# A change to a kernel

A Trainium2 kernel in Tile for eight cores. Each change is traced through the code before it is run; then its result is given, and at the end why.

## The inputs

From the reference program:

~~~python
kernel_name = 'mk_perceiver_d1_seqx_r2_171e0f'
~~~

The reference program's inputs, by name, type and shape, before any split over the cores:

~~~text
x: bfloat16 [16, 64, 512]
ctx_1024: bfloat16 [16, 1601, 512]
L0_xattn_Wq: bfloat16 [512, 512]
L0_xattn_Wk: bfloat16 [512, 512]
L0_xattn_Wv: bfloat16 [512, 512]
L0_xattn_Wp: bfloat16 [512, 512]
L0_xattn_bp: bfloat16 [512]
L0_attn_Wq: bfloat16 [512, 512]
L0_attn_bq: bfloat16 [512]
L0_attn_Wk: bfloat16 [512, 512]
L0_attn_bk: bfloat16 [512]
L0_attn_Wv: bfloat16 [512, 512]
L0_attn_bv: bfloat16 [512]
L0_attn_Wo: bfloat16 [512, 512]
L0_attn_bo: bfloat16 [512]
L0_ffn_W_fc: bfloat16 [2048, 512]
L0_ffn_W_proj: bfloat16 [512, 2048]
~~~

## The kernel

This version passes the check below.

~~~python
from fractions import Fraction
import ml_dtypes
import numpy as np
import concourse.bass as bass
from concourse import mybir
from concourse.kernels.custom_comms.operand import DstId, remote_transfer
from concourse.libnrt import CoreAddress, get_dma_mask_from_physical, logical_to_physical_core_id
from concourse.masks import make_identity
B3 = ("core_a", "core_b", "hbm")
BF = mybir.dt.bfloat16
F32 = mybir.dt.float32
AF = mybir.ActivationFunctionType
OP = mybir.AluOpType
NH, HD, D, NQ, NK, NB = 16, 32, 512, 64, 1601, 2
FF = 2048
EPS = 1e-5
SC = HD ** -0.5
SUM_RANGE = 1e13
def input_shard_spec():
    return {"x": (B3, None, None), "ctx_1024": (B3, None, None)}
def lif_thresholds(beta=Fraction(9, 10), thr=Fraction(1), steps=5):
    pieces = [(None, None, Fraction(0), Fraction(0), 0)]
    for _ in range(steps):
        new = []
        for lo, hi, a, c, n in pieces:
            cuts = [lo]
            if a > 0:
                t = (thr - c) / a
                if (lo is None or t > lo) and (hi is None or t < hi):
                    cuts.append(t)
            cuts.append(hi)
            for l, h in zip(cuts, cuts[1:]):
                fired = (a > 0 and l is not None and a * l + c >= thr) or (a == 0 and c > thr)
                a2, c2 = beta * a + 1, beta * c - (thr if fired else 0)
                t = (thr - c2) / a2
                if (l is None or t > l) and (h is None or t < h):
                    new.append((l, t, a2, c2, n))
                    new.append((t, h, a2, c2, n + 1))
                else:
                    new.append((l, h, a2, c2, n + (l is not None and a2 * l + c2 >= thr)))
        pieces = new
    out = []
    for (_, h, _, _, n), (l, _, _, _, m) in zip(pieces, pieces[1:]):
        assert h == l and m >= n
        out += [float(h)] * (m - n)
    assert len(out) == steps and pieces[0][4] == 0
    return out
def tables():
    bf = ml_dtypes.bfloat16
    bias = -(2.0 ** np.linspace(-4.0, -0.3, NH))[:, None] * np.arange(NQ)[None, :]
    E = np.repeat(np.exp(bias).reshape(2, 2, 4, NQ).transpose(1, 3, 0, 2).reshape(128, 8)[:, :, None], HD, axis=2).astype(bf)
    ind = np.zeros((4, 128), bf)
    ali = np.zeros((4, 4, 2, NQ), bf)
    for half in range(2):
        a = np.stack([np.stack([bias[4 * (2 * gh + half) + r] for gh in range(2)]) for r in range(4)]) / SC
        hi = a.astype(bf)
        ali[half], ali[2 + half] = hi, (a - hi.astype(np.float64)).astype(bf)
        ind[half, half * 64:half * 64 + 64] = ind[2 + half, half * 64:half * 64 + 64] = 1
    sel = np.zeros((128, 2, NQ), bf)
    for r in range(4):
        for gh in range(2):
            sel[32 * r + gh, gh, :] = 1
    return {"E": E, "ind": ind, "ali": ali, "sel": sel}
def kernel(tc, ins, outs):
    nc = tc.nc
    PS = bass.MemoryType.PSUM
    x, ctx = ins["x"], ins["ctx_1024"]
    cf = ctx.rearrange("b s d -> (b s) d")
    xf = x.rearrange("b s d -> (b s) d")
    taus = lif_thresholds()
    consts = tables()
    with (
        tc.tile_pool(name="w", bufs=1) as wp,
        tc.tile_pool(name="work", bufs=1) as wk,
        tc.tile_pool(name="pt", bufs=3) as ptp,
        tc.tile_pool(name="pm", bufs=3, space=PS) as pm,
        tc.tile_pool(name="pa", bufs=1, space=PS) as pa,
    ):
        nc.scalar.preload_act_table_set("natural_log_exp_and_others")
        def wload(name, shape=(128, 4, 512)):
            return wp.tile(list(shape), BF, name=name)
        yT = wload("yT", (128, 4, NB * NK + 14))
        ytail = wload("ytail", (128, 4, 16))
        x_all = wload("x_all", (128, 512))
        x_row = wload("x_row", (128, 2, 512))
        Wk, Wv, Wq, Wp = (wload(n) for n in ("Wk", "Wv", "Wq", "Wp"))
        aq, ak, av, ao = (wload(n) for n in ("aqT", "akT", "avT", "aoT"))
        fc = wload("fcT", (128, 4, FF))
        pj = wload("pjT", (128, 16, 512))
        bor, bvE = wload("bor", (64, 512)), wload("bvE", (128, 8, HD))
        bq, bk = (wload(n, (128, 4)) for n in ("bq", "bk"))
        E, ind, ali, sel = (wload(n, c.shape) for n, c in consts.items())
        def natural(w):
            return w.rearrange("(k p) e -> p k e", p=128)
        def tr(out, in_):
            nc.sync.dma_start_transpose(out=out, in_=in_)
        def ytr(a, b):
            tr(yT[:, :, a:b], cf[a:b, :])
        wk_in = natural(ins["L0_xattn_Wk"])
        nc.scalar.dma_start(out=Wk[:, :, 0:256], in_=wk_in[:, :, 0:256])
        ytr(0, 256)
        nc.scalar.dma_start(out=Wk[:, :, 256:512], in_=wk_in[:, :, 256:512])
        ytr(256, 512)
        nc.scalar.dma_start(out=x_all[:], in_=xf)
        nc.scalar.dma_start(out=Wv[:], in_=natural(ins["L0_xattn_Wv"]))
        ytr(512, 1024)
        nc.scalar.dma_start(out=Wq[:], in_=natural(ins["L0_xattn_Wq"]))
        for a, b in ((1024, 1616), (1616, 2128), (2128, 2640), (2640, 3200)):
            ytr(a, b)
        tr(ytail[:], cf[3186:3202, :])
        nc.gpsimd.tensor_copy(yT[:, :, 3200:3202], ytail[:, :, 14:16])
        nc.sync.dma_start(out=Wp[:], in_=natural(ins["L0_xattn_Wp"]))
        nc.sync.dma_start(out=x_row[0:64], in_=x.rearrange("b s d -> s b d"))
        for b in range(2):
            nc.sync.dma_start(out=x_row[64:128, b, :], in_=ins["L0_xattn_bp"][:].partition_broadcast(64))
        nc.sync.dma_start(out=bor[:], in_=ins["L0_attn_bo"][:].partition_broadcast(64))
        for t, (n, c) in zip((E, ind, ali, sel), consts.items()):
            nc.sync.dma_start(out=t[:], in_=nc.inline_tensor(c, name="tbl_" + n)[:])
        with nc.allow_non_contiguous_dma(reason="small bias columns"):
            for t, n in ((bq, "bq"), (bk, "bk")):
                nc.sync.dma_start(out=t[:], in_=ins["L0_attn_" + n].rearrange("(k p) -> p k", p=128))
        for h in range(2):
            for a in range(2):
                c0 = (2 * a + h) * 128
                nc.sync.dma_start(out=bvE[h * 64:(h + 1) * 64, a * 4:(a + 1) * 4, :],
                                  in_=ins["L0_attn_bv"][c0:c0 + 128].partition_broadcast(64).rearrange("p (r d) -> p r d", r=4))
        nc.gpsimd.tensor_mul(bvE[:], bvE[:], E[:])
        for t, n in ((aq, "Wq"), (ak, "Wk"), (av, "Wv"), (ao, "Wo")):
            tr(t[:], ins["L0_attn_" + n][:, :])
        for i in range(4):
            tr(fc[:, :, i * 512:(i + 1) * 512], ins["L0_ffn_W_fc"][i * 512:(i + 1) * 512, :])
        for i in range(4):
            tr(pj[:, i * 4:(i + 1) * 4, :], ins["L0_ffn_W_proj"][:, i * 512:(i + 1) * 512])
        ident = wload("ident", (128, 128))
        make_identity(nc, ident[:])
        twice = wload("twice", (128, 64))
        for h in range(2):
            nc.gpsimd.tensor_copy(twice[h * 64:(h + 1) * 64, :], ident[h * 64:(h + 1) * 64, h * 64:(h + 1) * 64])
        ones = wload("ones", (128, 32))
        nc.gpsimd.memset(ones[:], 1.0)
        epsc = wp.tile([128, 1], F32, name="epsc")
        nc.gpsimd.memset(epsc[:], EPS)
        negm = wload("negm", (128, 4, 32))
        nc.gpsimd.memset(negm[:], 0.0)
        def mm(shape, dtype=F32, tag="mm"):
            return pm.tile(list(shape), dtype, tag=tag, name=tag)
        turn = [""]
        def wtile(shape, dtype, tag):
            tag = tag + turn[0]
            return wk.tile(list(shape), dtype, tag=tag, name=tag)
        def ln_apply_T(X, mv, n, tag, then=lambda: None):
            rs = wtile([n, 2], F32, "rs")
            nc.scalar.activation(rs[:, 0:1], mv[:, 1:2], AF.Ln, bias=epsc[:n, :])
            nc.scalar.activation(rs[:, 1:2], rs[:, 0:1], AF.Exp, scale=-0.5)
            xn = wtile([n, 512], BF, "xn" + tag)
            for c in range(2):
                nc.vector.tensor_scalar(xn[:, c * 256:(c + 1) * 256], X[c], mv[:, 0:1], rs[:, 1:2], OP.subtract, OP.mult)
            then()
            yield
            tp = mm([128, 4, n], BF)
            for k in range(4):
                nc.tensor.transpose(tp[:, k, :], xn[:, k * 128:(k + 1) * 128], ident[:n, :n])
            xT = wtile([128, 4, n], BF, "xT" + tag)
            nc.vector.tensor_copy(xT[:], tp[:])
            return xT
        def recip(out, in_, tag):
            l = wtile([128, 256], F32, tag)
            nc.scalar.activation(l[:], in_, AF.Ln)
            nc.scalar.activation(out, l[:], AF.Exp, scale=-1.0)
        KT = wload("KT", (128, 4, NK))
        V = wload("V", (128, 13, 512))
        QT = wload("QT", (128, 4, 128))
        res = wload("res", (128, 2, 256))
        def kproj(b, c):
            k0 = b * NK + c * 512
            k1 = min(k0 + 512, (b + 1) * NK)
            parts = [(k0, k1)] if b or c else [(0, 256), (256, 512)]
            for g2 in ((0, 1), (2, 3)):
                for a, e in parts:
                    for g in g2:
                        p = mm([128, 512])
                        for k in range(4):
                            nc.tensor.matmul(p[:, :e - a], lhsT=Wk[:, k, g * 128:(g + 1) * 128], rhs=yT[:, k, a:e], start=k == 0, stop=k == 3)
                        (nc.scalar.copy if g == 3 else nc.vector.tensor_copy)(KT[:, g, a - b * NK:e - b * NK], p[:, :e - a])
                        yield
        def vproj(b, t):
            k0 = b * NK + t * 128
            n = min(128, (b + 1) * NK - k0)
            p = mm([128, 512])
            for k in range(4):
                nc.tensor.matmul(p[:n, :], lhsT=yT[:, k, k0:k0 + n], rhs=Wv[:, k, :], start=k == 0, stop=k == 3)
            (nc.scalar.copy if t % 2 else nc.vector.tensor_copy)(V[:n, t, :], p[:n, :])
        def scores(b, ts):
            sc = pa.tile([128, 4, 512], F32, tag="sc", name="sc")
            for i, t in enumerate(ts):
                k0 = t * 128
                n = min(128, NK - k0)
                for g in range(4):
                    for r in range(4):
                        nc.tensor.matmul(sc[:n, r, i * 256 + g * 64:i * 256 + g * 64 + 64], lhsT=KT[r * 32:(r + 1) * 32, g, k0:k0 + n],
                                         rhs=QT[r * 32:(r + 1) * 32, g, b * 64:(b + 1) * 64], start=True, stop=True, tile_position=(r * 32, 0))
            n = min(128, NK - ts[0] * 128)
            pt = ptp.tile([128, 4, 512], BF, tag="pt", name="pt")
            w = 256 * len(ts)
            nc.scalar.activation(pt[:n, :, :w], sc[:n, :, :w], AF.Exp, scale=SC)
            if len(ts) == 1:
                return pt, pt
            ps = ptp.tile([128, 4, 256], BF, tag="ps", name="ps")
            nc.vector.tensor_add(ps[:], pt[:, :, 0:256], pt[:, :, 256:512])
            return pt, ps
        def pv(b, ts, pts, acc):
            pt, ps = pts
            for i, t in enumerate(ts):
                n = min(128, NK - t * 128)
                last = t == 12
                for g in range(4):
                    for r in range(4):
                        h = 4 * g + r
                        nc.tensor.matmul(acc[r * 32:(r + 1) * 32, g * 64:(g + 1) * 64], lhsT=V[:n, t, h * 32:(h + 1) * 32],
                                         rhs=pt[:n, r, i * 256 + g * 64:i * 256 + (g + 1) * 64], start=t == 0 and g == 0, stop=last,
                                         tile_position=(0, r * 32), skip_group_check=True)
            for r in range(4):
                nc.tensor.matmul(acc[r * 32:(r + 1) * 32, 256:512], lhsT=ones[:n, :], rhs=ps[:n, r, 0:256],
                                 start=False, stop=last, tile_position=(0, r * 32), skip_group_check=True)
        accs, fill, flag_value = {}, [], []
        bad = wp.tile([128, 1], BF, name="bad")
        nc.gpsimd.memset(bad[:], 0.0)
        flag = wp.tile([1, 1], mybir.dt.int32, name="flag")
        def xattn(b):
            pend = None
            for c in range(7):
                ts = [2 * c, 2 * c + 1] if c < 6 else [12]
                if b == 0 and c < 2:
                    yield from kproj(0, c)
                elif c % 2 == 0 and (b or c > 2):
                    yield from kproj(b, c // 2)
                if b == 0 and c == 0:
                    pro = prologue()
                    for t in range(4):
                        next(pro, None)
                        vproj(b, t)
                elif b or c > 1:
                    for t in ts:
                        vproj(b, t)
                        yield
                pt = scores(b, ts)
                if pend:
                    if b not in accs:
                        accs[b] = pa.tile([128, 512], F32, tag="acc", name="acc")
                    pv(b, *pend, accs[b])
                yield c == 6 or None
                pend = (ts, pt)
            pv(b, *pend, accs[b])
            yield
        def xattn_max(b):
            nm = wtile([64, 4, 32], BF, "nm")
            nc.vector.memset(nm[:], 0.0)
            part = wtile([64, 4], F32, "part")
            for g in range(4):
                for r in range(4):
                    for j in range(4):
                        w = min(512, NK - j * 512)
                        p = mm([64, 512])
                        nc.tensor.matmul(p[:, :w], lhsT=QT[r * 32:(r + 1) * 32, g, b * 64:(b + 1) * 64], rhs=KT[r * 32:(r + 1) * 32, g, j * 512:j * 512 + w],
                                         start=True, stop=True, tile_position=(r * 32, 0))
                        nc.vector.tensor_reduce(part[:, j:j + 1], p[:, :w], mybir.AxisListType.X, OP.max)
                    nc.vector.tensor_reduce(nm[:, r, g:g + 1], part[:], mybir.AxisListType.X, OP.max, negate=True)
            mp = mm([128, 64], BF)
            nc.tensor.transpose(mp[:], nm[:].rearrange("q r c -> q (r c)"), ident[:64, :64])
            mT = wtile([128, 64], BF, "nmT")
            nc.vector.tensor_copy(mT[:], mp[:])
            qb, mb = (wtile([128, 4, 4, 64], BF, n) for n in ("qb", "mb"))
            nc.vector.memset(qb[:], 0.0)
            for r in range(4):
                nc.vector.tensor_copy(qb[r * 32:(r + 1) * 32, :, r, :], QT[r * 32:(r + 1) * 32, :, b * 64:(b + 1) * 64])
            nc.vector.tensor_tensor(mb[:], ident[:].rearrange("p (r c) -> p c r", r=4)[:, 0:4, :].unsqueeze(3).to_broadcast([128, 4, 4, 64]),
                                    mT[:].unsqueeze(1).unsqueeze(1).to_broadcast([128, 4, 4, 64]), OP.mult)
            one = wtile([128, 128], BF, "one")
            nc.vector.memset(one[:], 1.0)
            sums = pa.tile([128, 512], F32, tag="acc", name="acc")
            vals = [mm([128, 2, 256]) for _ in range(2)]
            for c in range(7):
                ts = [2 * c, 2 * c + 1] if c < 6 else [12]
                sc = pa.tile([128, 4, 512], F32, tag="sc", name="sc")
                for i, t in enumerate(ts):
                    n = min(128, NK - t * 128)
                    for g in range(4):
                        out = sc[:n, g, i * 256:(i + 1) * 256]
                        nc.tensor.matmul(out, lhsT=KT[:, g, t * 128:t * 128 + n], rhs=qb[:, g, :, :].rearrange("p r q -> p (r q)"), start=True, stop=False)
                        nc.tensor.matmul(out, lhsT=one[:, :n], rhs=mb[:, g, :, :].rearrange("p r q -> p (r q)"), start=False, stop=True)
                pt = ptp.tile([128, 4, 512], BF, tag="pt", name="pt")
                w = 256 * len(ts)
                nc.scalar.activation(pt[:n, :, :w], sc[:n, :, :w], AF.Exp, scale=SC)
                for i, t in enumerate(ts):
                    for g in range(4):
                        nc.tensor.matmul(vals[g // 2][:, g % 2, :], lhsT=V[:n, t, g * 128:(g + 1) * 128], rhs=pt[:n, g, i * 256:(i + 1) * 256],
                                         start=t == 0 and g % 2 == 0, stop=t == 12, skip_group_check=True)
                    for r in range(4):
                        nc.tensor.matmul(sums[r * 32:(r + 1) * 32, 256:512], lhsT=ones[:n, :], rhs=pt[:n, :, i * 256 + r * 64:i * 256 + (r + 1) * 64],
                                         start=t == 0, stop=t == 12, tile_position=(0, r * 32), skip_group_check=True)
            acc = wtile([128, 512], F32, "accs")
            nc.vector.tensor_copy(acc[:, 256:512], sums[:, 256:512])
            for r in range(4):
                for g in range(4):
                    nc.vector.tensor_copy(acc[r * 32:(r + 1) * 32, g * 64:(g + 1) * 64], vals[g // 2][r * 32:(r + 1) * 32, g % 2, r * 64:(r + 1) * 64])
            accs[b] = acc
        def prologue():
            st = wtile([128, 6], F32, "st")
            nc.vector.bn_stats(st[:], x_all[:])
            mv = wtile([128, 2], F32, "mv")
            nc.vector.bn_aggr(mv[:], st[:])
            xT = yield from ln_apply_T([x_all[:, 0:256], x_all[:, 256:512]], mv, 128, "a")
            yield
            p = mm([128, 4, 128])
            for g in range(4):
                for k in range(4):
                    nc.tensor.matmul(p[:, g, :], lhsT=Wq[:, k, g * 128:(g + 1) * 128], rhs=xT[:, k, :], start=k == 0, stop=k == 3)
            nc.vector.tensor_copy(QT[:], p[:])
            yield
        def two_banks(n, w):
            t = pa.tile([128, 4, 512], F32, tag="sc", name="sc")
            return [t[:n, i, 0:w] for i in range(2)]
        def out_proj(aT, W, add, split, banks=None):
            w = 512 // split
            X = banks or [mm([64, w])[:] for _ in range(split)]
            st = wtile([64, split, 6], F32, "st2")
            for c in range(split):
                nc.tensor.matmul(X[c], lhsT=twice[:], rhs=add[:, c * w:(c + 1) * w], start=True, stop=False)
            yield
            for c in range(split):
                for g in range(4):
                    nc.tensor.matmul(X[c], lhsT=aT[:, g, :], rhs=W[:, g, c * w:(c + 1) * w], start=False, stop=g == 3)
                nc.vector.bn_stats(st[:, c, :], X[c])
            mv = wtile([64, 2], F32, "mv2")
            nc.vector.bn_aggr(mv[:], st[:].rearrange("p a b -> p (a b)"))
            return [X[c * split // 2][:, c * 256 % w:c * 256 % w + 256] for c in range(2)] + X, mv
        def v4(ap):
            return ap.rearrange("p (g q) -> p g q", g=4)
        def tail(b, redo=False):
            acc = accs[b]
            aT = wtile([128, 4, 64], BF, "aT")
            rec = wtile([128, 256], F32, "rec")
            recip(rec[:], acc[:, 256:512], "lns")
            nc.vector.tensor_tensor(aT[:], v4(acc[:, 0:256]), v4(rec[:]), OP.mult)
            if not redo:
                ext = wtile([128, 2], F32, "ext")
                nc.vector.tensor_reduce(ext[:, 0:1], acc[:, 256:512], mybir.AxisListType.X, OP.max)
                nc.vector.tensor_reduce(ext[:, 1:2], acc[:, 256:512], mybir.AxisListType.X, OP.min)
                nc.vector.scalar_tensor_tensor(bad[:], ext[:, 0:1], SUM_RANGE, bad[:], OP.is_gt, OP.add)
                nc.vector.scalar_tensor_tensor(bad[:], ext[:, 1:2], 1.0 / SUM_RANGE, bad[:], OP.is_lt, OP.add)
            x1, mv = yield from out_proj(aT, Wp, x_row[:, b, :], 1, two_banks(64, 512)[:1] if b else None)
            x1s = wtile([64, 512], F32, "x1s")
            xhl = wtile([128, 512], BF, "xhl")
            n1 = yield from ln_apply_T(x1, mv, 64, "b", lambda: nc.scalar.copy(x1s[:], x1[2]))
            nc.gpsimd.tensor_add(x1s[:], x1s[:], bor[:])
            nc.gpsimd.tensor_copy(xhl[0:64, :], x1s[:])
            nc.gpsimd.tensor_sub(xhl[64:128, :], x1s[:], xhl[0:64, :])
            yield
            qk = []
            for w, bias, nm in ((aq, bq, "q2"), (ak, bk, "k2")):
                p = mm([128, 4, 64])
                for g in range(4):
                    for k in range(4):
                        nc.tensor.matmul(p[:, g, :], lhsT=w[:, k, g * 128:(g + 1) * 128], rhs=n1[:, k, :], start=k == 0, stop=k == 3)
                t = wtile([128, 4, 64], BF, nm)
                nc.vector.tensor_tensor(t[:], p[:], bias[:].unsqueeze(2).to_broadcast([128, 4, 64]), OP.add)
                qk.append(t)
            yield
            sq = pa.tile([128, 4, 512], F32, tag="sc", name="sc")
            for r in range(4):
                nc.tensor.matmul(sq[:, r, 0:128], lhsT=ind[:], rhs=ali[:, r, :, :], start=True, stop=False, skip_group_check=True)
            for g in range(4):
                for r in range(4):
                    h0 = (g % 2) * 64
                    nc.tensor.matmul(sq[h0:h0 + 64, r, (g // 2) * 64:(g // 2) * 64 + 64], lhsT=qk[0][r * 32:(r + 1) * 32, g, :], rhs=qk[1][r * 32:(r + 1) * 32, g, :],
                                     start=False, stop=True, tile_position=(r * 32, h0), skip_group_check=True)
            nc.vector.tensor_reduce(negm[:, :, 0:2], sq[:, :, 0:128].rearrange("p r (c k) -> p r c k", c=2), mybir.AxisListType.X, OP.max, negate=True)
            p = mm([128, 256])
            for k in range(4):
                for b2 in range(2):
                    nc.tensor.matmul(p[b2 * 64:(b2 + 1) * 64, :], lhsT=n1[:, k, :], rhs=av[:, k, :].rearrange("p (a b e) -> p b a e", a=2, b=2)[:, b2],
                                     start=k == 0, stop=k == 3, tile_position=(0, b2 * 64), skip_group_check=True)
            v2, v2f = wtile([128, 8, HD], BF, "v2"), wtile([128, 8, HD], F32, "v2f")
            nc.vector.tensor_tensor(v2f[:], p[:].rearrange("p (h d) -> p h d", h=8), E[:], OP.mult)
            nc.gpsimd.tensor_add(v2[:], v2f[:], bvE[:])
            yield
            mp = mm([128, 128], BF)
            nc.tensor.transpose(mp[:], negm[:].rearrange("p r c -> p (r c)"), ident[:])
            mT = wtile([128, 128], BF, "mT")
            nc.vector.tensor_copy(mT[:], mp[:])
            if b and not redo:
                nbad = mm([1, 1])
                nc.tensor.matmul(nbad[:], lhsT=bad[:], rhs=ones[:, 0:1], start=True, stop=True)
                nc.vector.tensor_copy(flag[:], nbad[:])
            sc = pa.tile([128, 4, 512], F32, tag="sc", name="sc")
            hs = [(a, b2, r) for a in range(2) for b2 in range(2) for r in range(4)]
            for a, b2, r in hs:
                nc.tensor.matmul(sc[b2 * 64:(b2 + 1) * 64, r, a * 64:(a + 1) * 64], lhsT=qk[1][r * 32:(r + 1) * 32, 2 * a + b2, :], rhs=qk[0][r * 32:(r + 1) * 32, 2 * a + b2, :],
                                 start=a == 0, stop=False, tile_position=(r * 32, b2 * 64), skip_group_check=True)
            for a, b2, r in hs:
                nc.tensor.matmul(sc[b2 * 64:(b2 + 1) * 64, r, a * 64:(a + 1) * 64], lhsT=sel[r * 32:(r + 1) * 32, a, :], rhs=mT[r * 32:(r + 1) * 32, b2 * 64:(b2 + 1) * 64],
                                 start=False, stop=True, tile_position=(r * 32, b2 * 64), skip_group_check=True)
            p2 = wtile([128, 4, 128], BF, "p2")
            nc.scalar.activation(p2[:], sc[:, :, 0:128], AF.Exp, scale=SC)
            yield
            o = pa.tile([128, 4, 512], F32, tag="sc", name="sc")
            for bank, lhs in ((2, E), (0, v2)):
                for a, b2, r in hs:
                    nc.tensor.matmul(o[r * 32:(r + 1) * 32, bank + b2, a * 64:(a + 1) * 64], lhsT=lhs[b2 * 64:(b2 + 1) * 64, a * 4 + r, :], rhs=p2[b2 * 64:(b2 + 1) * 64, r, a * 64:(a + 1) * 64],
                                     start=True, stop=True, tile_position=(b2 * 64, r * 32), skip_group_check=True)
            oT = wtile([128, 4, 64], BF, "oT")
            rec = wtile([128, 2, 128], F32, "rec2")
            ln2 = wtile([128, 2, 128], F32, "ln2")
            nc.scalar.activation(ln2[:], o[:, 2:4, 0:128], AF.Ln)
            nc.scalar.activation(rec[:], ln2[:], AF.Exp, scale=-1.0)
            nc.vector.tensor_tensor(oT[:].rearrange("p (a b) q -> p b a q", a=2), o[:, 0:2, 0:128].rearrange("p b (a q) -> p b a q", a=2),
                                    rec[:].rearrange("p b (a q) -> p b a q", a=2), OP.mult)
            x2, mv = yield from out_proj(oT, ao, xhl[:], b + 1)
            x5 = wtile([128, 256], F32, "x5")
            for c in range(2):
                nc.scalar.mul(x5[c * 64:(c + 1) * 64, :], x2[c], 5.0 if b else 1.0)
            n2 = yield from ln_apply_T(x2, mv, 64, "c")
            yield
            hT = wtile([128, 16, 64], BF, "hT")
            ys, y0 = [], []
            def ffn1(f4):
                p = mm([128, 4, 64])
                for f in range(4):
                    ff = f4 * 4 + f
                    for k in range(4):
                        nc.tensor.matmul(p[:, f, :], lhsT=fc[:, k, ff * 128:(ff + 1) * 128], rhs=n2[:, k, :], start=k == 0, stop=k == 3)
                rl = wtile([128, 4, 64], F32, "rl" + "ab"[f4 % 2])
                nc.scalar.activation(rl[:], p[:], AF.Relu)
                nc.vector.tensor_tensor(hT[:, f4 * 4:(f4 + 1) * 4, :], rl[:], p[:], OP.mult)
            def ffn2(f4):
                if f4 == 0:
                    if b == 0:
                        y0.append(mm([128, 256]))
                        ys.extend([y0[0][:, c * 128:(c + 1) * 128] for c in range(2)])
                    else:
                        ys.extend([two_banks(128, 128)[0], pa.tile([128, 128], F32, tag="acc", name="acc")[:]])
                for c, y in enumerate(ys):
                    for f in range(f4 * 4, f4 * 4 + 4):
                        for hf in range(2):
                            c0 = hf * 256 + c * 128
                            nc.tensor.matmul(y[hf * 64:(hf + 1) * 64, :], lhsT=hT[:, f, :], rhs=pj[:, f, c0:c0 + 128], start=f == 0 and (b or c) == b, stop=f == 15,
                                             tile_position=(0, hf * 64), skip_group_check=True)
            order = [(ffn1, 0), (ffn1, 1), (ffn1, 2), (ffn2, 0), (ffn2, 1), (ffn2, 2)]
            order.insert(3 if b else 6, (ffn1, 3))
            for stage, f4 in order:
                stage(f4)
                yield
            ffn2(3)
            if b == 0:
                ysb = wtile([128, 256], F32, "ysb")
                nc.scalar.copy(ysb[:], y0[0][:])
                for tau in taus:
                    spk = wtile([128, 256], F32, "spk")
                    nc.gpsimd.tensor_scalar(spk[:], ysb[:], tau, 0.2, OP.is_gt, OP.mult)
                    nc.gpsimd.tensor_add(res[:, b, :] if tau == taus[-1] else x5[:], x5[:], spk[:])
            else:
                for tau in taus:
                    for c, y in enumerate(ys):
                        xs = x5[:, c * 128:(c + 1) * 128]
                        nc.vector.scalar_tensor_tensor(xs, y, tau, xs, OP.is_gt, OP.add)
                nc.scalar.mul(res[:, b, 0:128], x5[:, 0:128], 0.2)
                nc.vector.tensor_scalar(res[:, b, 128:256], x5[:, 128:256], 0.2, None, OP.mult)
            yield
        warm = wload("warm", (128, 512))
        nc.vector.memset(warm[:], 0.0)
        every = wload("every", (128, 8, 512))
        nc.gpsimd.memset(every[:], 0.0)
        of = outs[0].rearrange("(r b) s (h c) -> h s r b c", b=2, h=2)
        def send(cc, b):
            slot = cc.sems[b]
            cs = slice(b * 256, (b + 1) * 256)
            for arm in tc.SwitchCoreId([mybir.EngineType.Pool], n=128):
                rank = arm.logical % 8
                phys = [logical_to_physical_core_id(arm.logical - rank + r, arm.node_id_4) for r in range(8)]
                if rank == 0:
                    nc.gpsimd.tensor_copy(every[:, 0, cs], res[:, b, :])
                    if b == 0:
                        cc.wait_entry_barrier(synchronizes=[every[:, 1:8, :]])
                    n = sum(get_dma_mask_from_physical(p, phys[0]).bit_count() for p in phys[1:])
                    cc.wait_inc(slot, n, acquire=[every[:, 1:8, cs]])
                else:
                    to = CoreAddress.from_physical(phys[0])
                    cc.remote_dma_fused([remote_transfer(
                        dst_ids=[DstId(rid=to.rid, pnc=to.pnc)], dma_engine_mask=get_dma_mask_from_physical(phys[rank], phys[0]),
                        remote_sem=slot.sem, src=res[:, b, :], dst=every[:, rank, cs])])
        def store(b):
            for h in range(2):
                nc.sync.dma_start(out=of[h, :, :, b, :], in_=every[h * 64:(h + 1) * 64, :, b * 256:(b + 1) * 256])
        PE = {mybir.EngineType.PE}
        with tc.manual_schedule(engines=PE):
            pw = mm([128, 512])
            for _ in range(8):
                nc.tensor.matmul(pw[:], lhsT=warm[:, 0:128], rhs=warm[:], start=True, stop=True)
            u0, u1 = xattn(0), xattn(1)
            for mark in u0:
                if mark:
                    break
            next(u1)
            next(u0)
            t0, t1 = tail(0), tail(1)
            def step(t, k):
                turn[0] = k
                more = next(t, False) is None
                turn[0] = ""
                return more
            for i, mark in enumerate(u1, 1):
                for _ in range([1, 4, 9, 10, 11, 13, 22, 24, 28].count(i)):
                    step(t0, "0")
                if mark:
                    break
            def play(seq):
                for k in seq:
                    if k in "01":
                        step((t0, t1)[int(k)], k)
                    elif k == "v":
                        flag_value.append(nc.values_load(flag[0:1, 0:1], min_val=0, max_val=512))
                    elif k == "e":
                        next(u1)
                    elif k == "f":
                        fill.append(pa.tile([128, 512], F32, tag="acc", name="acc"))
                        warmup(1)
                    else:
                        warmup(int(k[1:]))
            def warmup(n):
                for i in range(n):
                    nc.tensor.matmul(fill[-1][:, 256:512], lhsT=warm[:, 0:128], rhs=warm[:, 0:256], start=True, stop=True, skip_group_check=True)
            play("0 e 1 0 0 1 f 0 0 0 d3 1 d4 1 0 1 d2 1 0 1 v d8 1 d16".split())
        with tc.collective(replica_groups=[list(range(8))], shared_outs=[every[:, 1:8, :]], sems=2) as cc:
            with tc.If(flag_value[0] < 1) as safe:
                send(cc, 0)
                with tc.manual_schedule(engines=PE):
                    play(['1', 'f', 'd2', '1', '1', '1', '1'])
                    while step(t1, "1"):
                        pass
                send(cc, 1)
            with safe.Else():
                turn[0] = "0"
                for b in (1, 0):
                    if b == 0:
                        for c in range(4):
                            for _ in kproj(0, c):
                                pass
                        for t in range(13):
                            vproj(0, t)
                    xattn_max(b)
                    for _ in tail(b, True):
                        pass
                turn[0] = ""
                send(cc, 0)
                send(cc, 1)
        store(0)
        store(1)
~~~

## The check

Each version is built for the chip and then run in the instruction-level simulator with its race detector on. The run must end, and the outputs must be finite and agree with the reference within bounds. A version can fail by a data race, a semaphore race, a deadlock, NaN or inf, wrong values, a read of memory that it has not written, or a refusal by the build. The simulator fills memory that was never written with NaN and refuses most reads of bytes that still belong to an earlier tile. Tile gives a tile its slot at its first write; tiles of one tag take their slots in the order in which the code first writes them, while other ready work may be reordered; a deadlock over slots is found when the kernel is built. The race detector takes semaphore waits and drains, with what follows from them, as order. Queue order serves between TensorE's matmuls and transposes, except in the row-tile case below; on another engine it does not order a compute instruction's write after an earlier compute instruction's read, whatever the distance. It also counts as data races, when nothing orders them, two engines on one PSUM bank and 32-partition quadrant, reads included; two matmuls from different row tiles of one tiling mode into one bank and quadrant; and two Pool instructions in which different Q7 cores both read or both write the same 16 partitions, the cores being counted from each operand's start partition. A wait on an engine's compute instruction covers its earlier compute instructions. Most reads of SBUF or PSUM bytes last written under another tensor's name are refused, padding included.

## Change 1, to the kernel above

~~~diff
--- before.py
+++ after.py
@@ -418,11 +418,11 @@
             x2, mv = yield from out_proj(oT, ao, xhl[:], b + 1)
             x5 = wtile([128, 256], F32, "x5")
             for c in range(2):
-                nc.scalar.mul(x5[c * 64:(c + 1) * 64, :], x2[c], 5.0 if b else 1.0)
+                nc.scalar.mul(x5[c * 64:(c + 1) * 64, :], x2[c], 5.0)
             n2 = yield from ln_apply_T(x2, mv, 64, "c")
             yield
             hT = wtile([128, 16, 64], BF, "hT")
-            ys, y0 = [], []
+            ys = []
             def ffn1(f4):
                 p = mm([128, 4, 64])
                 for f in range(4):
@@ -432,38 +432,37 @@
                 rl = wtile([128, 4, 64], F32, "rl" + "ab"[f4 % 2])
                 nc.scalar.activation(rl[:], p[:], AF.Relu)
                 nc.vector.tensor_tensor(hT[:, f4 * 4:(f4 + 1) * 4, :], rl[:], p[:], OP.mult)
-            def ffn2(f4):
-                if f4 == 0:
-                    if b == 0:
-                        y0.append(mm([128, 256]))
-                        ys.extend([y0[0][:, c * 128:(c + 1) * 128] for c in range(2)])
-                    else:
-                        ys.extend([two_banks(128, 128)[0], pa.tile([128, 128], F32, tag="acc", name="acc")[:]])
-                for c, y in enumerate(ys):
+            w = 128 * (2 - b)
+            def ffn2(f4, cs):
+                if not ys:
+                    ys.extend([two_banks(128, w)[0], pa.tile([128, w], F32, tag="acc", name="acc")[:]] if b else [mm([128, w])[:]])
+                for c in cs:
                     for f in range(f4 * 4, f4 * 4 + 4):
                         for hf in range(2):
-                            c0 = hf * 256 + c * 128
-                            nc.tensor.matmul(y[hf * 64:(hf + 1) * 64, :], lhsT=hT[:, f, :], rhs=pj[:, f, c0:c0 + 128], start=f == 0 and (b or c) == b, stop=f == 15,
-                                             tile_position=(0, hf * 64), skip_group_check=True)
-            order = [(ffn1, 0), (ffn1, 1), (ffn1, 2), (ffn2, 0), (ffn2, 1), (ffn2, 2)]
-            order.insert(3 if b else 6, (ffn1, 3))
-            for stage, f4 in order:
-                stage(f4)
+                            nc.tensor.matmul(ys[c][hf * 64:(hf + 1) * 64, :], lhsT=hT[:, f, :], rhs=pj[:, f, hf * 256 + c * w:hf * 256 + (c + 1) * w],
+                                             start=f == 0, stop=f == 15, tile_position=(0, hf * 64), skip_group_check=True)
+            def lif(c, ts):
+                xs = x5[:, c * w:(c + 1) * w]
+                for tau in ts:
+                    nc.vector.scalar_tensor_tensor(xs, ys[c], tau, xs, OP.is_gt, OP.add)
+            for st in "F0 F1 F2 F3 Y0 Y1a Y2a Y3a Y1b Y2b Y3b".split() if b else "F0 F1 F2 Y0 Y1 Y2 F3 Y3".split():
+                f4 = int(st[1])
+                if st[0] == "F":
+                    ffn1(f4)
+                else:
+                    ffn2(f4, {"a": (0,), "b": (1,)}.get(st[2:], range(len(ys) or b + 1)))
+                if st == "Y3a":
+                    lif(0, taus)
+                    nc.scalar.mul(res[:, b, 0:128], x5[:, 0:128], 0.2)
+                if st != "Y3b":
+                    yield
+            if b == 0:
+                lif(0, taus[:3])
                 yield
-            ffn2(3)
-            if b == 0:
-                ysb = wtile([128, 256], F32, "ysb")
-                nc.scalar.copy(ysb[:], y0[0][:])
-                for tau in taus:
-                    spk = wtile([128, 256], F32, "spk")
-                    nc.gpsimd.tensor_scalar(spk[:], ysb[:], tau, 0.2, OP.is_gt, OP.mult)
-                    nc.gpsimd.tensor_add(res[:, b, :] if tau == taus[-1] else x5[:], x5[:], spk[:])
+                lif(0, taus[3:])
+                nc.scalar.mul(res[:, b, :], x5[:], 0.2)
             else:
-                for tau in taus:
-                    for c, y in enumerate(ys):
-                        xs = x5[:, c * 128:(c + 1) * 128]
-                        nc.vector.scalar_tensor_tensor(xs, y, tau, xs, OP.is_gt, OP.add)
-                nc.scalar.mul(res[:, b, 0:128], x5[:, 0:128], 0.2)
+                lif(1, taus)
                 nc.vector.tensor_scalar(res[:, b, 128:256], x5[:, 128:256], 0.2, None, OP.mult)
             yield
         warm = wload("warm", (128, 512))
@@ -529,7 +528,7 @@
             def warmup(n):
                 for i in range(n):
                     nc.tensor.matmul(fill[-1][:, 256:512], lhsT=warm[:, 0:128], rhs=warm[:, 0:256], start=True, stop=True, skip_group_check=True)
-            play("0 e 1 0 0 1 f 0 0 0 d3 1 d4 1 0 1 d2 1 0 1 v d8 1 d16".split())
+            play("0 e 1 0 0 1 f 0 0 0 d3 1 d4 1 0 1 d2 1 0 1 0 v d8 1 d16".split())
         with tc.collective(replica_groups=[list(range(8))], shared_outs=[every[:, 1:8, :]], sems=2) as cc:
             with tc.If(flag_value[0] < 1) as safe:
                 send(cc, 0)
~~~

### Trace

1. Hunks in order.
 - Hunk 1: the `x5` scale becomes 5.0 for both batches; `y0` goes.
 - Hunk 2: `w = 128 * (2 - b)`; `ffn2(f4, cs)` indexes `ys[c]`. Batch 0 uses one `mm` tile [128, 256], batch 1 uses a bank of `sc` plus an `acc` tile.
 - Hunk 2, schedule: a string of stages replaces `order`, each stage yielding except "Y3b". `lif` replaces the GpSimd spike loop; tags `ysb` and `spk` vanish; `res` is written by `nc.scalar.mul`.
 - Hunk 3: one extra "0" token before `v` in `play`.

2. Arithmetic of hunk 1. The old batch 0 kept x2 and added 0.2 per spike. The new one keeps 5·x2, adds 1.0 per spike (`OP.is_gt, OP.add`), then multiplies by 0.2. With five thresholds the result is x2 + 0.2·n in both. Values agree.

3. Does `w` collide with the earlier `for w, bias, nm in (...)` in `tail`? The assignment `w = 128 * (2 - b)` comes after that loop and before any call of `ffn2` or `lif`, so both closures see 256 or 128. `out_proj` has its own `w`. Closed.

4. Matmul shapes, b=0: w=256, c=0. With hf=0 the columns are 0:256, with hf=1 they are 256:512, written to partitions 0:64 and 64:128 of one `mm` tile (1 KiB of a 2 KiB bank). `start=f == 0` happens once per hf, in different quadrants (0-1 and 2-3), so neither clears the other's bits: the Trainium skill's PSUM page gives the zero region as bank times written quadrants. f runs 0..15 in the order F0 F1 F2 Y0 Y1 Y2 F3 Y3; Y3 uses f=12..15, written by F3 before it. For b=1, w=128: c=0 takes columns 0:128 and 256:384, c=1 takes 128:256 and 384:512, in different banks. Each starts at f=0. Right.

5. Which c does each stage run? `range(len(ys) or b + 1)` is evaluated before the call. b=0, Y0: len is 0, so range(1); later range(1). b=1, Y0: range(2); then "a" gives (0,), "b" gives (1,). For b=1 each c receives f4 0, 1, 2, 3. Complete.

6. Operands of `lif`: in0 is PSUM `ys[c]`, in1 and out are SBUF `x5`, on VectorE. One PSUM tensor input, which is allowed. For b=1, `lif(0, taus)` reads the `sc` bank while PE fills the `acc` bank; different banks, no conflict. `res[:, 1, 0:128]` is written after it by ScalarE, and the rest after Y3b by VectorE. Legal.

7. Can the longer life of batch 0's `mm` tile exhaust the three slots? It is first written at Y0. Step 7 of `t1` takes two `mm` tiles for `out_proj(..., b + 1)`: one plus two is three. The next `mm` tile, the transpose of `t1` step 9, comes inside the `If`, after Y3 is already placed on PE. Reads by `lif` on VectorE need nothing later on PE. No cycle.

8. How many steps does `tail(0)` now need? Yields, old: `out_proj` 1, `ln_apply_T` 2, after `xhl` 3, after `qk` 4, after `v2` 5, after `p2` 6, `out_proj` 7, `ln_apply_T` 8, after `n2` 9, seven stages 10 to 16, then `ffn2(3)` and the spikes ending at 17. New: nine as before; eight stages F0 10, F1 11, F2 12, Y0 13, Y1 14, Y2 15, F3 16, Y3 17 (`if st != "Y3b": yield` holds for "Y3"); `lif(0, taus[:3])` then yield 18; `lif(0, taus[3:])` and `nc.scalar.mul(res[:, b, :], x5[:], 0.2)` then yield 19. So the `res` write sits in the 19th step.

9. How many steps are played? In the `u1` loop, the trips at [1, 4, 9, 10, 11, 13, 22, 24, 28] give nine if i reaches 28. Yields of `xattn(1)` up to the mark: c=0 gives 4+2+1=7, c=1 3, c=2 7, c=3 3, c=4 7, c=5 3, c=6 4+1+1=6, total 36. One is taken by `next(u1)` beforehand, so i runs to 35. Nine steps are made.

10. Tokens "0" in the new string: "0" (1); "0 0" (3); "0 0 0" (6); before "1 d2" (7); after "d2 1" (8); the added one before `v` (9). The sum is 9 + 9 = 18. The old count was 9 + 8 = 17, matching the 17 steps of step 8, so the counting method agrees with the passing code. The new need is 19.

11. Is step 19 run elsewhere? Inside `tc.If`, `play(['1', 'f', 'd2', '1', '1', '1', '1'])` holds no "0", and the `while step(t1, "1")` loop drains only `t1`. The Else arm builds a new `tail(b, True)`. Nothing resumes `t0`. Hence in the main path `lif(0, taus[3:])` and the write of `res[:, 0, :]` are never emitted.

12. Who writes `res[:, 0, :]` then? `res = wload("res", (128, 2, 256))` has no memset. In the safe arm `send(cc, 0)` comes first: rank 0 does `nc.gpsimd.tensor_copy(every[:, 0, cs], res[:, b, :])` and other ranks use `src=res[:, b, :]` with b=0. At that point no instruction has written any part of `res`; batch 1's half is written later by `t1`, in columns 256:512 only. The read is of bytes never written, on every core and schedule in which the flag is below 1.

13. Remaining places. `flag` is loaded after `t1` step 6 (seven "1" tokens precede `v`), so it is written. The Else arm runs `tail` fully and writes `res`. The setup inputs should keep sums within 1e13, so the safe arm runs.

14. Weighing: every other change closes. The missed last step of `tail(0)` is certain, leaving `res[:, 0, :]` unwritten when it is sent. The forecast is a refused read of unwritten memory. A builder complaint about a tile read before its first write is a possible alternative form, since `res` has no write at all before that read; the printed lines do not show such a check.

Verdict before the run: it reads memory that it has not written, or goes out of bounds (chance of passing: 3 in 100).

### Result

The version read memory that it had not written, or went out of bounds.

~~~text
concourse.bass_interp.WorkerFailure: Worker process crashed during simulation: 1 (exit code 1)
Worker 1 raised RuntimeError: Attempt to read data for sbuf tensor res_191 (id: 36) accessed memory that's uninitialized
~~~

## Trying a fix

Steps 8 to 12 of the trace found it: `res_191` in Worker 1's message is `res`, whose batch 0 half is written only in resumption 19 of `tail(0)`, while 18 are played. A repair must play one more "0" before the `If`; the token after the last "1" keeps the split of `lif`.

~~~diff
--- before.py
+++ after.py
@@ -529,5 +529,5 @@
                 for i in range(n):
                     nc.tensor.matmul(fill[-1][:, 256:512], lhsT=warm[:, 0:128], rhs=warm[:, 0:256], start=True, stop=True, skip_group_check=True)
-            play("0 e 1 0 0 1 f 0 0 0 d3 1 d4 1 0 1 d2 1 0 1 0 v d8 1 d16".split())
+            play("0 e 1 0 0 1 f 0 0 0 d3 1 d4 1 0 1 d2 1 0 1 0 v d8 1 0 d16".split())
         with tc.collective(replica_groups=[list(range(8))], shared_outs=[every[:, 1:8, :]], sems=2) as cc:
             with tc.If(flag_value[0] < 1) as safe:
~~~

The tokens now give ten steps on top of the nine of the `u1` loop, so step 19 emits `lif(0, taus[3:])` and the write of `res[:, 0, :]` ahead of `send(cc, 0)`. The added step has no TensorE work and takes no PSUM tile; step 8 of `t1`, now before it, takes no new `mm` tile either. The remaining risk is a second fault, in the new order of batch 1, that the unwritten read hid. That risk looks small. Chance of passing: 92 in 100.

The patched version passed the check.

The run confirms that the added "0" plays the last step of `tail(0)` in time; it does not prove each hunk alone, and the patched version was not run on a chip. The patch cures the fault and gives up no hunk. "A repair must play one more "0"" is too strong: dropping the `yield` after `lif(0, taus[:3])` would also bring the write into a played step.

## Why change 1 failed

The rule is that a generator emits only the segments it is advanced through, and a tile has to be written before most reads of it, here the copy and the send of `res`; it comes from the code and the message. Before the change, 17 steps were needed and 17 played, which protected `send(cc, 0)`. A chip would be harmed: rank 0 would copy, and the other ranks would send, whatever SBUF held in batch 0's half (not run).

The trace in hindsight. Steps 8 to 12 decided it, by the right cause, and the recounts of yields and tokens in them hold. Step 13 rested on a guess, "should keep sums within 1e13". The failing result supports it, since the Else arm runs `tail(b, True)` to its end and writes all of `res` before sending. That result also settles the doubt in step 14: the build raised no complaint and the simulator refused the read. The patched version passed with one more step and no other change.

To carry over. When a change adds, removes or moves yields in a generator that is stepped a fixed number of times, or changes the steps that are played, recount the yields against every step played, in loops as well as by tokens, and check that the segment holding the final write is reached before its reader.
